# A change to a kernel

A Trainium2 kernel in raw Bass. Each change is traced through the code before it is run; then its result is given, and at the end why.

## The inputs

From the reference program:

~~~python
kernel_name = 'mk_hybrid_d1_jaxref_r8_a42d21'
~~~

The reference program's inputs, by name, type and shape:

~~~text
L0_attn_a_u: float32 [16, 256, 128]
L0_attn_a_W_in: float32 [548, 128]
L0_attn_a_conv_w: float32 [288, 1, 4]
L0_attn_a_conv_b: float32 [288]
L0_attn_a_dt_bias: float32 [4]
L0_attn_a_A_log: float32 [4]
L0_attn_a_D: float32 [4]
L0_attn_a_norm_w: float32 [256]
L0_attn_a_W_out: float32 [128, 256]
L0_attn_b_Win: float32 [512, 128]
L0_attn_b_A_log: float32 [256, 16]
L0_attn_b_WB: float32 [16, 128]
L0_attn_b_WC: float32 [16, 128]
L0_attn_b_Wdt: float32 [256, 128]
L0_attn_b_bdt: float32 [256]
L0_attn_b_dt_bias: float32 [256]
L0_attn_b_gamma: float32 [256]
L0_attn_b_beta: float32 [256]
L0_attn_b_Wout: float32 [128, 256]
L0_ffn_wqkv: float32 [2, 128, 1536]
L0_ffn_q_scale: float32 [2, 64]
L0_ffn_k_scale: float32 [2, 64]
L0_ffn_wo: float32 [2, 512, 128]
L0_ffn_ln_g: float32 [2, 128]
L0_ffn_ln_b: float32 [2, 128]
L0_ffn_w1: float32 [2, 128, 682]
L0_ffn_b1: float32 [2, 682]
L0_ffn_w2: float32 [2, 341, 128]
L0_ffn_b2: float32 [2, 128]
~~~

## The kernel

This version passes the check below. Parts that the changes do not touch are left out, as marked.

~~~python
import numpy as np
import concourse.bass as bass
from concourse import mybir
from contextlib import ExitStack
D, SEQ, BATCH = 128, 256, 16
NT = 2 * SEQ
PAIRS = BATCH // 2
NTOK = BATCH * SEQ
HEADS, DH, WINDOW, DEPTH = 8, 64, 64, 2
INNER = HEADS * DH
HID = 341
HID_TILES = [(0, 128), (128, 128), (256, HID - 256)]
DI = 256
NS = 16
# ... lines 15 to 23 left out
    at, out = 0, {}
# ... lines 25 to 28 left out
FIRST, N_FIRST = layout([
# ... lines 30 to 34 left out
REST, N_REST = layout(
# ... lines 36 to 39 left out
BF, N_BF = layout([("ident16", 128), ("band", 256), ("causal", 384), ("sel", 32 * 128)])
def program(nc, x_in, first_in, rest_in, bf_in, out):
# ... lines 42 to 44 left out
    with ctx:
# ... lines 46 to 49 left out
        X = sb("X", [128, NTOK])
        first = sb("first", [128, N_FIRST])
        rest = sb("rest", [128, N_REST])
        tabs16 = sb("tabs16", [128, N_BF], bf16)
        def F(name, a=0, b=None, p=128):
            at, n = FIRST[name]
            return first[0:p, at + a:at + (n if b is None else b)]
        def W(name, a=0, b=None, p0=0, p=128):
            at, n = REST[name]
            return rest[p0:p, at + a:at + (n if b is None else b)]
# ... lines 60 to 76 left out
        psum = ctx.enter_context(nc.psum_tensor("psum", [128, 8, 512], f32))
        bank = [psum[:, k, :] for k in range(8)]
        STAT = bank[7]
# ... lines 80 to 82 left out
        LRS2 = sb("LRS2", [128, NT])
        CEN2 = sb("CEN2", [128, NT])
        LSQ2 = sb("LSQ2", [128, NT])
# ... lines 86 to 94 left out
        eps_col = sb("eps_col", [128, 1])
        unscale_col = sb("unscale_col", [128, 1])
        a_exp = sb("a_exp", [128, 16])
        sg_bias = sb("sg_bias", [128, 2 * NS])
        th_bias = sb("th_bias", [128, 2 * NS])
        dt_bias_b = sb("dt_bias_b", [128, 2])
        out_bias_b = sb("out_bias_b", [128, 1])
        tab = sb("tab", [128, DEPTH, 2, 4, DH])
        b1f = sb("b1f", [128, DEPTH, 6])
        in_first = sem("in_first")
        in_x = sem("in_x")
        in_rest = sem("in_rest")
        pre_a = sem("pre_a")
        pre_aexp = sem("pre_aexp")
        pre_ps = sem("pre_ps")
        pre_b = sem("pre_b")
        ZS = shared("ssd", [128, 2, NT])
        Y = shared("ssd", [128, 2, NT])
        YS = shared("ssd", [128, 2, NT])
# ... lines 114 to 120 left out
        SEG_BANK, Y_BANK, CB_BANK, X_BANK = (bank[0], bank[1]), (bank[2], bank[3]), bank[4], (bank[6], bank[5])
# ... lines 122 to 124 left out
        XN = shared("ssd", [128, 2, SEQ + CONV - 1])
# ... lines 126 to 137 left out
        a_xt = sem("a_xt")
# ... lines 139 to 147 left out
        a_yd = sem("a_yd")
# ... lines 149 to 151 left out
        a_log = sem("a_log")
# ... lines 153 to 155 left out
        a_x = sem("a_x")
        SLOTS = DEPTH * PAIRS
        R = shared("layers", [128, NTOK])
        QKT = [shared("layers", [128, 8, NT]) for _ in range(2)]
        VT = [shared("layers", [128, 6, INNER]) for _ in range(2)]
        OT = [shared("layers", [128, 4, NT]) for _ in range(2)]
# ... lines 162 to 175 left out
        GE = shared("layers", [128, 3, NT])
        S_BANK, P_BANK, O_BANK = (bank[0], bank[1]), bank[2], bank[0][:, 256:512]
# ... lines 178 to 217 left out
        inner, outer = Norm("fi"), Norm("fo")
# ... lines 219 to 232 left out
        HS = shared("mamba", [128, DEEP, NT])
        CS = shared("mamba", [128, 2, NT])
# ... lines 235 to 240 stand in the diff
        m_rg = sem("m_rg")
        m_ab = sem("m_ab")
# ... lines 243 to 252 left out
        m_zs = sem("m_zs")
# ... lines 254 to 270 left out
        m_g = sem("m_g")
        m_mean = sem("m_mean")
        m_cen = sem("m_cen")
        m_sq = sem("m_sq")
        m_var = sem("m_var")
        m_log = sem("m_log")
        m_rs = sem("m_rs")
        m_n = sem("m_n")
        m_out = sem("m_out")
        m_x = sem("m_x")
# ... lines 281 to 283 left out
        class Slot:
            def __init__(self, eng, ph, i, j, last=None):
                self.eng, self.ph, self.i, self.j = eng, ph, i, j
                last = j if last is None else last
                self.looped = not isinstance(i, int)
                self.post = 1 <= j and last <= SLOTS
                self.pre = -1 <= j and last <= SLOTS - 2
                self.ahead = last + 2 < SLOTS
                self.outer = last + 2 < PAIRS
                self.last = last
            def has(self, m):
                return 0 <= self.j + m and self.last + m < SLOTS
            def side(self, m=0):
                return (self.j + m) % 2
            def layer(self, m):
                assert (self.j + m) // PAIRS == (self.last + m) // PAIRS
                return (self.j + m) // PAIRS
            def tokens(self, m):
                at = (self.j + m) % PAIRS * NT
                return bass.ds(self.i * (2 * NT) + at, NT) if self.looped else slice(at, at + NT)
            def wait_ge(self, semaphore, per, n, slot=0):
                self.count(semaphore, 2 * per, per * (SLOTS * self.ph + self.j + slot) + n)
            def wait_pair(self, semaphore, slot):
                self.count(semaphore, 2, PAIRS * self.ph + (self.j + slot) % PAIRS + 1)
            def count(self, semaphore, per_turn, const):
                if not self.looped:
                    if const > 0:
                        self.eng.wait_ge(semaphore, const)
                else:
                    assert const > 0
                    self.eng.wait_ge(semaphore, self.i * per_turn + const)
            def heads(self, g):
# ... lines 316 to 322 stand in the diff
                    slot(Slot(eng, ph, i, j, j + 2))
            for n in range(6, PAIRS + 1):
                slot(Slot(eng, ph, 0, n))
            with eng.Fori(0, PAIRS // 2 - 2) as i:
                for j in (PAIRS + 1, PAIRS + 2):
                    slot(Slot(eng, ph, i, j, j + PAIRS - 6))
            for n in range(SLOTS - 3, SLOTS + 1):
                slot(Slot(eng, ph, 0, n))
        class Turn:
            def __init__(self, eng, i, j):
                self.eng, self.i, self.j = eng, i, j
                self.looped = not isinstance(i, int)
                self.states = 0 <= j < PAIRS
# ... lines 336 to 341 stand in the diff
                    assert const > 0
                    self.eng.wait_ge(semaphore, self.i * (2 * per) + const)
                elif const > 0:
                    self.eng.wait_ge(semaphore, const)
            def tokens(self, m):
                at = (self.j + m) * NT
                return bass.ds(self.i * (2 * NT) + at, NT) if self.looped else slice(at, at + NT)
        def pairs(eng, turn):
            turn(Turn(eng, 0, -1))
            turn(Turn(eng, 0, 0))
            with eng.Fori(0, PAIRS // 2 - 1) as i:
# ... lines 353 to 366 stand in the diff
            h -= behind + FIRST_ITEM
            m, h = (1, h) if h >= 0 else (0, h + 8 * SPACING)
# ... lines 369 to 371 left out
        def _(sp_):
            sp_.dma_start(first[:, :], first_in).then_inc(in_first, 16)
            sp_.dma_start(X[:, :], x_in).then_inc(in_x, 16)
            sp_.dma_start(tabs16[:, :], bf_in).then_inc(in_first, 16)
            sp_.dma_start(rest[:, :], rest_in).then_inc(in_rest, 16)
# ... lines 377 to 392 left out
        def _(pool):
            pool.wait_ge(in_first, 32)
            def pool_heads(t):
# ... lines 396 to 400 left out
            def decays(t):
                t.wait_ge(a_adt, 1, 1)
                for q in range(8):
                    b, h = divmod(q, SSD_HEADS)
                    t.wait_ge(a_seg, 8, q - 1)
                    a = adt[:, t.j % 2, :].rearrange("p (b t h) -> p b t h", b=2, t=2)[:, b, :, h:h + 1]
                    nc.gpsimd.tensor_tensor(AM[:, q % 2, 0:2, :], F("strict").rearrange("p (t s) -> p t s", t=2),
# ... lines 408 to 414 stand in the diff
            def scaled(k, m, n):
                k.wait_ge(f_rope, 8, n + 1, slot=m)
                k.wait_ge(f_sr, 8, n + 1, slot=m)
                heads = CQ[:, n % 2, :].rearrange("p (h d) -> p h d", d=DH)
                nc.gpsimd.tensor_tensor(heads, heads, SR[:, n % 2, :].unsqueeze(2).to_broadcast([128, HEADS, DH]),
# ... lines 420 to 426 left out
            def square_centred(wait, norm, centred, square):
                wait(norm.cen)
                nc.gpsimd.tensor_tensor(square, centred, centred, ALU.mult).then_inc(norm.sq, 1)
            def pool_slot(k):
# ... lines 431 to 434 left out
                for g in range(8):
# ... lines 436 to 441 left out
                    if k.outer and g == 0:
                        square_centred(outer_at, outer, CEN2[:, :], LSQ2[:, :])
                    if k.post and g == 2:
# ... lines 445 to 451 stand in the diff
                t.wait_ge(m_cs, NS, s + 1)
                t.wait_ge(m_hs, STEPS, k + 1)
# ... lines 454 to 462 left out
            def pool_turn(t):
                for k in range(STEPS):
                    if t.states:
                        if k >= 2:
# ... lines 467 to 472 stand in the diff
                        t.wait_ge(m_ln, 1, 1, pair=1)
                        t.wait_ge(m_lost, 1, 1, pair=1)
                        nc.gpsimd.tensor_tensor(LV[:, :, :], LV[:, :, :], AV[:, :, :], ALU.subtract).then_inc(m_l1p, 1)
                    if k == 18:
                        t.wait_ge(m_l1p, 1, 1, pair=1)
                        t.wait_ge(m_max, 2, 2, pair=1)
                        nc.gpsimd.tensor_tensor(LV[:, :, :], LV[:, :, :], PV[:, :, :], ALU.add).then_inc(m_dt, 1)
# ... lines 480 to 484 left out
                for late in range(2):
                    if t.after:
                        weighted_input(t, late, pair=1)
# ... lines 488 to 494 stand in the diff
            mm = nc.tensor.matmul
            pe.wait_ge(in_first, 32)
# ... lines 497 to 534 left out
            def a_pe_beginning(t, h):
                if h == 2:
                    t.wait_ge(ln_out, 1, 1, pair=1)
                    t.wait_ge(a_xt, 4, 4)
                    for tt in range(4):
                        b, tile = divmod(tt, 2)
                        last = mm(X_BANK[1][:, 4 * tt:4 * tt + 4], XN[:, b, 3 + 128 * tile:131 + 128 * tile],
# ... lines 542 to 555 left out
                elif h in (14, 15):
                    part = h - 14
                    t.wait_ge(a_act, 6, 5 + part, pair=1)
                    for tt in (2 * part, 2 * part + 1):
                        for k in range(2):
                            at = 256 * (tt % 2) + 128 * k
                            last = nc.tensor.transpose(X_BANK[1 - part][:, at:at + 128],
                                                       XA[(t.j + 1) % 2][:, k, 128 * tt:128 * tt + 128], F("ident"))
                    last.then_inc(a_xtp, 1)
            def a_pe_ending(t, h):
                if h in (4, 5):
                    half = h - 4
# ... lines 568 to 581 stand in the diff
                for h in range(16):
                    if t.states and h % 2 == 0:
# ... lines 584 to 590 left out
                    if t.before:
                        a_pe_ending(t, h)
                    if t.after:
# ... lines 594 to 616 stand in the diff
                if j == 0:
                    k.wait_ge(f_qkt, 8, 4 * b + 4, slot=m)
            def scores(k, m, g):
# ... lines 620 to 623 left out
                for tile in range(2):
                    cols = slice(128 * tile, 128 * tile + 128)
                    for window in range(2):
                        at = first_key + 128 * tile + 64 * window
                        seen = first_key + (64 + 64 * window if tile else 0)
                        for s, rows in halves:
                            last = mm(s[64 * window:64 * window + 64, cols], q[rows, at:at + 64], key[rows, seen:seen + 128],
# ... lines 631 to 633 left out
            def flip(k, m, g):
                k.wait_ge(f_rp, 8, g + 1, slot=m)
                k.wait_ge(f_pta, 8, g, slot=m)
                for r in range(2):
                    for tile in range(2):
                        at = 256 * r + 128 * tile
                        last = nc.tensor.transpose(P_BANK[:, at:at + 128],
                                                   P[:, 2 * (g % 2) + r, 128 * tile:128 * tile + 128], F("ident"))
                last.then_inc(f_ptp, 1)
            def weigh(k, m, g, following):
# ... lines 644 to 655 left out
                for r, (o, head, pt) in enumerate(halves):
                    if r and following:
                        wait_scores(k, *following)
                    last = mm(o[:, 192:256], v[:, 2 * b + 1, head], pt[:, 192:256], start=True, stop=True)
                last.then_inc(f_pv, 1)
            def out_projection(k, half):
# ... lines 662 to 666 left out
                for j in (2 * half, 2 * half + 1):
                    last = mm(STAT, W(f"wo{l}", 128 * j, 128 * j + 128), OT[k.side(-1)][:, j, :], start=j == 0, stop=j == 3)
# ... lines 669 to 676 left out
            def hidden(k, half, m, done):
                at, size = HID_TILES[m]
# ... lines 679 to 698 left out
            def down_projection(k, m):
                size = HID_TILES[m][1]
                k.wait_ge(f_ga, 3, max(m, 1) + 1, slot=-1)
                last = mm(STAT, W(f"w2{k.layer(-1)}", 128 * m, 128 * m + 128, p=size), GE[0:size, m, :],
# ... lines 703 to 716 stand in the diff
                    k.wait_ge(f_h, 1, 1, slot=m)
                k.wait_ge(f_prod, 8, n - 1, slot=m)
                mm(QK_BANK[n % 2], HA[k.side(m)][:, 128 * tt:128 * tt + 128],
                   W(f"wqkv{k.layer(m)}", INNER * part, INNER * part + INNER), start=True, stop=True).then_inc(f_pj, 1)
            def project_v(k, tt):
# ... lines 722 to 728 left out
                mm(V_BANK, HA[k.side(1)][:, 128 * tt:128 * tt + 128], W(f"wqkv{k.layer(1)}", 2 * INNER, 3 * INNER),
                   start=True, stop=True).then_inc(f_vp, 1)
            def to_features(k, m, n):
# ... lines 732 to 734 left out
                for c in range(4):
# ... lines 736 to 742 stand in the diff
                    outer_var(k)
# ... lines 744 to 768 left out
            def pe_slot(k):
                for g in range(8):
                    if k.heads(g - 1):
                        if k.heads(g + 1):
                            k.wait_ge(f_nb, 16, 2 * k.heads(g + 1)[1] + 1, slot=k.heads(g + 1)[0])
# ... lines 774 to 779 stand in the diff
                        flip(k, *k.heads(g))
                    for h in range(4 * g, 4 * g + 4):
# ... lines 782 to 787 stand in the diff
                mm(dst, T16("sel", 128 * column, 128 * column + 128, p=96), BS[(t.j + pair) % 2][:, :],
                   start=True, stop=True).then_inc(done, 1)
# ... lines 790 to 793 left out
                spread(t, k // 2, B_BANK[k % 2], m_bb, pair)
# ... lines 795 to 818 stand in the diff
                    mm(SIDE, F("mean128"), X[:, t.tokens(1)], start=True, stop=True).then_inc(ln_mean, 1)
                elif k == 4:
                    pe_wait_ln(t, ln_sq)
                    mm(SIDE, F("mean128"), LSQ[:, :], start=True, stop=True).then_inc(ln_var, 1)
                elif k in (9, 10):
# ... lines 824 to 826 left out
                    else:
                        t.wait_ge(m_log, 1, 1, pair=-1)
# ... lines 829 to 852 left out
            def pe_turn(t):
                if t.states:
                    spread_c(t, 1)
                for k in range(STEPS):
# ... lines 857 to 861 left out
                    if t.before:
# ... lines 863 to 868 stand in the diff
                    spread_b(t, 0, pair=1)
                    spread_c(t, 0, pair=1)
                    spread_b(t, 1, pair=1)
                if t.states:
# ... lines 873 to 879 stand in the diff
            A = nc.scalar.activation
            EXP_LN = "natural_log_exp_and_others"
            nc.scalar.preload_act_table_set(EXP_LN)
# ... lines 883 to 885 left out
            def a_act_ending(t, h):
                if h == 2:
                    for half in range(2):
                        t.wait_ge(a_yg, 2, half + 1, pair=-1)
# ... lines 890 to 896 stand in the diff
                if h == 15:
                    t.wait_ge(ln_var, 1, 1, pair=2)
                    A(LLOG[:, :], STAT, ACT.Ln, bias=eps_col[:, :]).then_inc(ln_log, 1)
                    t.wait_ge(ln_log, 1, 1, pair=2)
                    A(LRS[:, :], LLOG[:, :], ACT.Exp, scale=-0.5).then_inc(ln_rs, 1)
            def a_act_beginning(t, h):
# ... lines 903 to 911 left out
                elif h == 12:
# ... lines 913 to 915 left out
                    for k, dst in enumerate((BA, CA)):
                        t.wait_ge(a_cv, 4, 4, pair=1)
                        rows = slice(32 * k, 32 * k + NS)
                        A(dst[side][:, :], BCT[rows, :, :].rearrange("p b t -> p (b t)"), ACT.Silu,
                          bias=F("a_convb_bc")[rows, :]).then_inc(a_act, 1)
# ... lines 921 to 924 left out
            def a_act_turn(t):
                for h in range(16):
# ... lines 927 to 931 left out
                    if t.before:
                        a_act_ending(t, h)
                    if t.after:
# ... lines 935 to 943 stand in the diff
                A(p[:, 0:128], p[:, 0:128], ACT.Exp, bias=NB[:, s, r, 0:1], scale=-1.0, accum_out=LS[:, s, r, 0:1])
                A(p[:, 128:256], p[:, 128:256], ACT.Exp, bias=NB[:, s, r, 1:2], scale=-1.0,
# ... lines 946 to 950 left out
            def inverse_root(norm, wait, variance, root):
                wait(norm.var)
                A(root, variance, ACT.Ln, bias=eps_col[:, :]).then_inc(norm.log, 1)
                wait(norm.log)
                A(root, root, ACT.Exp, scale=-0.5).then_inc(norm.rs, 1)
            def gelus(k):
                for m, (at, size) in enumerate(HID_TILES):
                    k.wait_ge(f_g, 3, m + 1, slot=-1)
                    A(GE[0:size, m, :], HID_BANK[1][m][0:size, :], ACT.Gelu,
                      bias=b1f[0:size, k.layer(-1), 3 + m:4 + m]).then_inc(f_ge, 1)
# ... lines 961 to 968 left out
            def norms(k, m, n):
                k.wait_ge(f_ss, 8, n + 1, slot=m)
                A(SL[:, n % 2, :], SS[:, n % 2, :], ACT.Ln, scale=SS_SCALE).then_inc(f_sl, 1)
                k.wait_ge(f_sl, 8, n + 1, slot=m)
                A(SR[:, n % 2, :], SL[:, n % 2, :], ACT.Exp, bias=unscale_col[:, :], scale=-0.5).then_inc(f_sr, 1)
            def features(k, m, n):
                tt, part = divmod(n, 2)
# ... lines 976 to 982 stand in the diff
                    k.wait_pair(semaphore, 2)
                if k.outer and h == 5:
                    inverse_root(outer, outer_at, STAT, LSQ2[:, :])
                if k.post and h == 14:
                    inverse_root(inner, inner_at, STAT, LSQ[:, :])
# ... lines 988 to 1007 left out
                        act_dense(k, h)
# ... lines 1009 to 1014 stand in the diff
                if k == 7:
                    for half in range(2):
                        t.wait_ge(m_cen, 2, half + 1, pair=-1)
# ... lines 1018 to 1024 stand in the diff
                if k == 5:
                    t.wait_ge(ln_cen, 1, LN_M + 1, pair=1)
                    A(LSQ[:, :], CEN[:, :], ACT.Square).then_inc(ln_sq, 1)
                elif k == 10:
                    t.wait_ge(ln_var, 1, LN_M + 1, pair=1)
                    A(LLOG[:, :], SIDE, ACT.Ln, bias=eps_col[:, :]).then_inc(ln_log, 1)
# ... lines 1031 to 1071 left out
            def act_turn(t):
                for k in range(STEPS):
                    if t.states:
# ... lines 1075 to 1079 left out
                        A(RG[:, k % DEEP, :], d, ACT.Sigmoid, bias=sg_bias[:, c:c + 1], scale=-1.0).then_inc(m_rg, 1)
# ... lines 1081 to 1086 left out
                    if k == 10:
                        nc.scalar.preload_act_table_set(EXP_LN)
                    if t.before:
# ... lines 1090 to 1101 stand in the diff
            v = nc.vector
            TT, TS, STT = v.tensor_tensor, v.tensor_scalar, v.scalar_tensor_tensor
            v.memset(eps_col[:, :], EPS)
# ... lines 1105 to 1115 left out
            for k in range(2):
                last = TS(F("a_wout", 128 * k, 128 * k + 128), F("a_wout", 128 * k, 128 * k + 128),
# ... lines 1118 to 1121 left out
            def a_dve_ending(t, h):
                if h == 0:
                    t.wait_ge(a_y, 8, 8, pair=-1)
                    for k in range(2):
                        STT(Y[:, k, :], XA[(t.j - 1) % 2][:, k, :], F("a_d", k, k + 1), Y_BANK[k], ALU.mult, ALU.add).then_inc(a_yd, 1)
                elif h == 1:
                    for k in range(2):
                        t.wait_ge(a_yd, 2, k + 1, pair=-1)
                        TT(Y[:, k, :], Y[:, k, :], ZA[(t.j - 1) % 2][:, k, :], ALU.mult).then_inc(a_yg, 1)
                elif h == 7:
                    t.wait_ge(a_rs, 1, 1, pair=-1)
                    for k in range(2):
                        t.wait_ge(a_yg, 2, k + 1, pair=-1)
                        TT(Y[:, k, :], Y[:, k, :], LRS2[:, :], ALU.mult).then_inc(a_yn, 1)
# ... lines 1136 to 1142 stand in the diff
                    t.wait_ge(a_cv, 4, i, pair=1)
                    if i == 0:
                        t.wait_ge(a_act, 6, 4)
                        t.wait_ge(a_z, 5, 3, pair=1)
                        TS(BCT[:, :, :], src, F("a_convc", 3, 4, p=48), None, ALU.mult).then_inc(a_cv, 1)
                    else:
                        STT(BCT[:, :, i:], src[:, :, 0:SEQ - i], F("a_convc", 3 - i, 4 - i, p=48), BCT[:, :, i:],
                            ALU.mult, ALU.add).then_inc(a_cv, 1)
# ... lines 1151 to 1168 left out
            def x_times_dt(t):
                for tt in range(4):
                    t.wait_ge(a_xtp, 2, tt // 2 + 1)
                    at = 256 * (tt % 2)
# ... lines 1173 to 1208 left out
            def a_dve_turn(t):
                for h in range(16):
# ... lines 1211 to 1214 left out
                    if t.states and h % 2 == 0:
# ... lines 1216 to 1221 left out
                        TT(MM[:, q % 4, :], LM[:, q % 2, :], CBM[:, q // 4, :], ALU.mult).then_inc(a_mm, 1)
                    if t.before:
                        a_dve_ending(t, h)
                    if t.after and h:
# ... lines 1226 to 1254 stand in the diff
                   src[64:128, :].rearrange("p (b t) -> p b t", b=2)[:, :, 0:SEQ - 1], 1.0, None, ALU.mult).then_inc(done, 1)
            def maxima(k, m, g, r):
                p, s = P[:, 2 * (g % 2) + r, :], g % 2
                v.tensor_tensor_reduce(p[:, 0:128], S_BANK[r][:, 0:128], T16("band", 0, 128), -1.0, 3e38,
                                       ALU.add, ALU.min, NB[:, s, r, 0:1])
                v.tensor_tensor_reduce(p[:, 128:256], S_BANK[r][:, 128:256], T16("band", 128, 256), -1.0, 3e38,
                                       ALU.add, ALU.min, NB[:, s, r, 1:2]).then_inc(f_nb, 1)
# ... lines 1262 to 1286 left out
            def centre(norm, wait, src, mean, dst):
                wait(norm.mean)
                TT(dst, src, mean, ALU.subtract).then_inc(norm.cen, 1)
            def normalise(norm, wait, centred, root, dst):
                wait(norm.rs)
                wait(norm.cen)
                TT(dst, centred, root, ALU.mult).then_inc(norm.out, 1)
            def gated(k, m):
                size = HID_TILES[m][1]
# ... lines 1296 to 1298 left out
            def after_feed_forward(k):
# ... lines 1300 to 1302 left out
                if k.layer(-1) == DEPTH - 1:
                    k.wait_ge(f_r2, 1, 1, slot=-1)
                    xs = X[:, k.tokens(-1)]
                    TT(xs, xs, r, ALU.add).then_inc(f_x, 1)
            def shift_ahead(k):
                if k.layer(2):
                    k.wait_ge(f_r2, 1, 1, slot=2 - PAIRS)
                else:
                    k.wait_pair(outer.out, 2)
# ... lines 1312 to 1317 stand in the diff
                k.wait_ge(f_xp, 8, n - 1, slot=m)
                x = QK_BANK[part].rearrange("p (h r d) -> p h r d", h=HEADS, r=2)
                t = tab[:, k.layer(m), tt % 2, :, :]
                TT(CQ[:, part, :].rearrange("p (h d) -> p h d", h=HEADS), QK_BANK[part].rearrange("p (h d) -> p h d", h=HEADS),
                   t[:, part, :].unsqueeze(1).to_broadcast([128, HEADS, DH]), ALU.mult)
                clipped(k, m, n)
                y = SQN[:, part, :].rearrange("p (h r d) -> p h r d", h=HEADS, r=2)
                for r in range(2):
                    sin = t[:, 2 + part, 32 * r:32 * r + 32].unsqueeze(1).to_broadcast([128, HEADS, 32])
                    last = TT(y[:, :, r, :], x[:, :, 1 - r, :], sin, ALU.mult)
                last.then_inc(f_prod, 1)
            def sums(k, m, n):
                k.wait_ge(f_sq, 8, n + 1, slot=m)
                k.wait_ge(f_sl, 8, n - 1, slot=m)
                v.reduce_sum(SM[:, n % 2, :], SQN[:, n % 2, :].rearrange("p (h d) -> p h d", d=DH), AX.X).then_inc(f_sm, 1)
# ... lines 1333 to 1339 stand in the diff
                    k.wait_pair(semaphore, 2)
                if k.ahead and h == 19:
                    shift_ahead(k)
                if k.outer and h == 2:
                    centre(outer, outer_at, X[:, k.tokens(2)], STAT, CEN2[:, :])
                if k.outer and h == 7:
# ... lines 1346 to 1363 left out
            def dve_slot(k):
                for g in range(8):
# ... lines 1366 to 1379 left out
                    dve_dense(k, 4 * g + 2)
# ... lines 1381 to 1386 stand in the diff
            dve.wait_ge(m_az, 1)
            def times_b(t, k):
                t.wait_ge(m_bb, STEPS, k + 1)
                t.wait_ge(m_wu, STEPS, k + 1)
                TT(B_BANK[k % 2], WU[:, k % DEEP, :], B_BANK[k % 2], ALU.mult).then_inc(m_vb, 1)
# ... lines 1392 to 1396 left out
            def times_c(t, k):
# ... lines 1398 to 1400 left out
                TT(PC[:, k % DEEP, :], HS[:, k % DEEP, :], C_BANK[k // 2 % 2], ALU.mult).then_inc(m_pce, 1)
            def dve_ending(t, k):
                if k in (0, 1):
                    t.wait_ge(m_acc, STEPS, STEPS - 1 + k, pair=-1)
                    t.wait_ge(m_zs, 2, k + 1, pair=-1)
                    TT(Y[:, k, :], ZM[(t.j - 1) % 2][:, k, :], ACC_BANK[k], ALU.mult).then_inc(m_g, 1)
                elif k in (3, 4):
# ... lines 1408 to 1414 stand in the diff
                    t.wait_ge(m_cen, 2, half + 1, pair=-1)
                    TT(Y[:, half, :], Y[:, half, :], LRS2[:, :], ALU.mult).then_inc(m_n, 1)
# ... lines 1417 to 1423 stand in the diff
                    TT(CEN[:, :], X[:, t.tokens(1)], SIDE, ALU.subtract).then_inc(ln_cen, 1)
                elif k == 9:
# ... lines 1426 to 1429 left out
                    TT(HN[:, :], CEN[:, :], LRS[:, :], ALU.mult).then_inc(ln_out, 1)
# ... lines 1431 to 1457 left out
            def dve_turn(t):
                if t.states:
                    times_b(t, 0)
                for k in range(STEPS):
# ... lines 1462 to 1466 left out
                            times_c(t, k)
                    if t.before:
# ... lines 1469 to 1476 stand in the diff
    one = np.ones((128, 128), np.float32)
    le = (p[:, None] <= p[None, :]).astype(np.float32)
    strict = (p[:, None] > p[None, :]).astype(np.float32)
    half = np.arange(0, DH, 2, dtype=np.float32)
    inv_freq = (1.0 / 10000.0 ** (half / DH)).astype(np.float32)
    t = np.arange(SEQ, dtype=np.float32)
# ... lines 1483 to 1490 left out
    rotary = np.stack(kinds, 1).reshape(2, 128, 4 * DH).transpose(1, 0, 2).reshape(128, 2 * 4 * DH)
# ... lines 1492 to 1509 left out
    for name, (at, n) in sizes.items():
# ... lines 1511 to 1513 left out
def kernel(**inputs):
# ... lines 1515 to 1520 left out
    A = {k[10:]: a for k, a in g.items() if k.startswith("L0_attn_a_")}
# ... lines 1522 to 1525 left out
    f.update({
# ... lines 1527 to 1529 left out
        "a_dtb": np.tile(A["dt_bias"][None, :], (128, 4)), "a_alog": np.tile(A["A_log"][None, :], (128, 4)),
# ... lines 1531 to 1533 left out
        b1 = np.zeros((2, 3 * 128), np.float32)
# ... lines 1535 to 1556 left out
~~~

## The check

Each version is built for the chip and then run in the instruction-level simulator with its race detector on. The run must end, and the outputs must be finite and agree with the reference within bounds. A version can fail by a data race, a semaphore race, a deadlock, NaN or inf, wrong values, a read of memory that it has not written, or a refusal by the build. The simulator fills memory that was never written with NaN and refuses most reads of bytes that still belong to an earlier tile. The race detector takes semaphore waits and drains, with what follows from them, as order. Queue order serves between TensorE's matmuls and transposes, except in the row-tile case below; on another engine it does not order a compute instruction's write after an earlier compute instruction's read, whatever the distance. It also counts as data races, when nothing orders them, two engines on one PSUM bank and 32-partition quadrant, reads included; two matmuls from different row tiles of one tiling mode into one bank and quadrant; and two Pool instructions in which different Q7 cores both read or both write the same 16 partitions, the cores being counted from each operand's start partition. A wait on an engine's compute instruction covers its earlier compute instructions. Most reads of SBUF or PSUM bytes last written under another tensor's name are refused, padding included.

## Change 1, to the kernel above

~~~diff
--- before.py
+++ after.py
@@ -235,6 +235,7 @@
         PC = shared("mamba", [128, DEEP, NT])
         B_BANK, C_BANK, ACC_BANK = (bank[0], bank[2]), (bank[1], bank[3]), (bank[4], bank[5])
         SIDE = bank[6]
+        CLOSE = bank[1]
         STEPS = 2 * NS
         m_bb = sem("m_bb")
         m_bc = sem("m_bc")
@@ -316,7 +317,7 @@
                 m, g = g // 8, g % 8
                 return (m, g) if self.has(m) else None
         def passes(eng, ph, slot):
-            for n in (-2, -1, 0, 1):
+            for n in (-1, 0, 1):
                 slot(Slot(eng, ph, 0, n))
             with eng.Fori(0, 2) as i:
                 for j in (2, 3):
@@ -336,6 +337,8 @@
                 self.before = 1 <= j
                 self.after = -1 <= j < PAIRS - 1
                 self.ahead = j < PAIRS - 2
+                self.final = j == PAIRS - 1
+                self.stat = CLOSE if j == PAIRS else STAT
             def wait_ge(self, semaphore, per, n, pair=0):
                 const = per * (self.j + pair) + n
                 if self.looped:
@@ -353,14 +356,13 @@
                 for j in (1, 2):
                     turn(Turn(eng, i, j))
             turn(Turn(eng, 0, PAIRS - 1))
-            turn(Turn(eng, 0, PAIRS))
         def staged(eng, turn):
             for j in (-2, -1, 0):
                 turn(Turn(eng, 0, j))
             with eng.Fori(0, PAIRS // 2 - 2) as i:
                 for j in (1, 2):
                     turn(Turn(eng, i, j))
-            for j in range(PAIRS - 3, PAIRS + 1):
+            for j in range(PAIRS - 3, PAIRS):
                 turn(Turn(eng, 0, j))
         FIRST_ITEM, SPACING = 2, 4
         def item(k, h, behind):
@@ -408,7 +410,6 @@
                                             a.to_broadcast([128, 2, 128]), ALU.mult)
                     nc.gpsimd.tensor_tensor(AM[:, q % 2, 2, :], F("ones"), a[:, 1, :].to_broadcast([128, 128]),
                                             ALU.mult).then_inc(a_am, 1)
-            staged(pool, pool_heads)
             def rotated(k, m, n):
                 k.wait_ge(f_prod, 8, n + 1, slot=m)
                 nc.gpsimd.tensor_tensor(CQ[:, n % 2, :], CQ[:, n % 2, :], SQN[:, n % 2, :], ALU.add).then_inc(f_rope, 1)
@@ -445,7 +446,12 @@
                         square_centred(inner_at, inner, CEN[:, :], LSQ[:, :])
             def layers_pool(ph):
                 passes(pool, ph, pool_slot)
-            pool.wait_ge(a_x, PAIRS)
+            def square_first(ph):
+                first = Slot(pool, ph, 0, -2)
+                square_centred(lambda semaphore: first.wait_pair(semaphore, 2), outer, CEN2[:, :], LSQ2[:, :])
+            staged(pool, pool_heads)
+            square_first(0)
+            pool.wait_ge(a_yd, 2 * PAIRS)
             layers_pool(0)
             def odd_times_c(t, s):
                 k = 2 * s + 1
@@ -467,6 +473,8 @@
                             weighted_input(t, k)
                         if k % 2 == 0 and k >= 4:
                             odd_times_c(t, k // 2 - 2)
+                    if t.final and k == 5:
+                        square_first(1)
                     if not t.after:
                         continue
                     if k == 16:
@@ -488,7 +496,7 @@
                     if t.states:
                         odd_times_c(t, NS - 2 + late)
             pairs(pool, pool_turn)
-            pool.wait_ge(m_x, PAIRS)
+            pool.wait_ge(m_g, 2 * PAIRS)
             layers_pool(1)
         @block.tensor
         def _(pe):
@@ -568,14 +576,14 @@
                     t.wait_ge(a_ysq, 2, half + 1, pair=-1)
                     if half == 0:
                         t.wait_ge(ln_log, 1, min(1, PAIRS - 1 - t.j), pair=1)
-                    last = mm(STAT, F("mean256"), YS[:, half, :], start=half == 0, stop=half == 1)
+                    last = mm(t.stat, F("mean256"), YS[:, half, :], start=half == 0, stop=half == 1)
                     if half:
                         last.then_inc(a_ms, 1)
                 elif h in (8, 9):
                     half = h - 8
                     t.wait_ge(a_yn, 2, half + 1, pair=-1)
                     t.wait_ge(a_log, 1, 1, pair=-1)
-                    last = mm(STAT, F("a_wout", 128 * half, 128 * half + 128), Y[:, half, :], start=half == 0, stop=half == 1)
+                    last = mm(t.stat, F("a_wout", 128 * half, 128 * half + 128), Y[:, half, :], start=half == 0, stop=half == 1)
                     if half:
                         last.then_inc(a_out, 1)
             def a_pe_turn(t):
@@ -594,23 +602,12 @@
                         a_pe_beginning(t, h)
                     if t.ahead:
                         a_pe_norm(t, h)
+                    if t.final:
+                        a_pe_final(t, h)
                     if t.states and h in (5, 9, 13):
                         heads_out(t, h // 4 - 1)
                 if t.states:
                     heads_out(t, 3)
-            staged(pe, a_pe_turn)
-            pe.wait_ge(in_rest, 16)
-            pe.wait_ge(a_x, PAIRS)
-            for l in range(DEPTH):
-                for g in range(2):
-                    for m, (at, size) in enumerate(HID_TILES):
-                        mm(bank[0][0:size, 8 * l + 3 * g + m:8 * l + 3 * g + m + 1],
-                           W(f"w1{l}", HID * g + at, HID * g + at + size), W(f"lb{l}"), start=True, stop=True)
-            for k in range(2):
-                last = mm(bank[0][:, 16:17], W("b_wout", 128 * k, 128 * k + 128), W("b_beta", k, k + 1),
-                          start=k == 0, stop=k == 1)
-            last.then_inc(pre_ps, 1)
-            pe.wait_ge(pre_b, 1)
             def wait_scores(k, m, g):
                 b, j = divmod(g, 4)
                 k.wait_ge(f_nb, 16, 2 * g, slot=m)
@@ -703,14 +700,14 @@
                           start=m == 0, stop=m == 2)
                 if m == 2:
                     last.then_inc(f_ff, 1)
-            def outer_mean(k):
+            def outer_mean(k, stat=STAT):
                 if k.j > -2:
                     k.wait_pair(outer.log, 1)
                 k.wait_ge(f_r2, 1, 1, slot=-2)
-                mm(STAT, F("mean128"), X[:, k.tokens(2)], start=True, stop=True).then_inc(outer.mean, 1)
-            def outer_var(k):
+                mm(stat, F("mean128"), X[:, k.tokens(2)], start=True, stop=True).then_inc(outer.mean, 1)
+            def outer_var(k, stat=STAT):
                 k.wait_pair(outer.sq, 2)
-                mm(STAT, F("mean128"), LSQ2[:, :], start=True, stop=True).then_inc(outer.var, 1)
+                mm(stat, F("mean128"), LSQ2[:, :], start=True, stop=True).then_inc(outer.var, 1)
             def project(k, m, n):
                 tt, part = divmod(n, 2)
                 if n == 0:
@@ -736,7 +733,39 @@
                     last = nc.tensor.transpose(T_BANK[:, 128 * c:128 * c + 128],
                                                CQ[:, part, 128 * c:128 * c + 128], F("ident"))
                 last.then_inc(f_xp, 1)
+            def small_sums(l):
+                for g in range(2):
+                    for m, (at, size) in enumerate(HID_TILES):
+                        mm(X_BANK[1][0:size, 8 * l + 3 * g + m:8 * l + 3 * g + m + 1],
+                           W(f"w1{l}", HID * g + at, HID * g + at + size), W(f"lb{l}"), start=True, stop=True)
+            def a_pe_final(t, h):
+                first = Slot(pe, 0, 0, -2)
+                if h == 2:
+                    t.wait_ge(a_xt, 4, 4)
+                    pe.wait_ge(a_x, 1)
+                    outer_mean(first, X_BANK[0])
+                elif h in (6, 10):
+                    pe.wait_ge(in_rest, 16)
+                    small_sums((h - 6) // 4)
+                elif h == 7:
+                    outer_var(first, X_BANK[0])
+                elif h == 11:
+                    for k in range(2):
+                        last = mm(X_BANK[1][:, 16:17], W("b_wout", 128 * k, 128 * k + 128), W("b_beta", k, k + 1),
+                                  start=k == 0, stop=k == 1)
+                    last.then_inc(pre_ps, 1)
+            def pe_closing(k, h):
+                if k.ph:
+                    at = {3: 1, 4: 2, 8: 5, 9: 6, 15: 13, 16: 14}
+                    if h in at:
+                        pe_ending(Turn(pe, 0, PAIRS), at[h])
+                else:
+                    at = {5: 4, 6: 5, 13: 8, 14: 9}
+                    if h in at:
+                        a_pe_ending(Turn(pe, 0, PAIRS), at[h])
             def pe_dense(k, h):
+                if k.j == -1:
+                    pe_closing(k, h)
                 if k.outer and h == 1:
                     outer_mean(k)
                 if k.outer and h == 4:
@@ -774,6 +803,8 @@
                         weigh(k, *k.heads(g - 1), k.heads(g + 2))
                     elif k.heads(g + 2):
                         wait_scores(k, *k.heads(g + 2))
+                    if k.j == -1 and g == 6:
+                        pe.wait_ge(m_x if k.ph else a_x, PAIRS)
                     if k.heads(g + 2):
                         scores(k, *k.heads(g + 2))
                     if k.heads(g):
@@ -782,6 +813,9 @@
                         pe_dense(k, h)
             def layers_pe(ph):
                 passes(pe, ph, pe_slot)
+            staged(pe, a_pe_turn)
+            pe.wait_ge(a_yd, 2 * PAIRS)
+            pe.wait_ge(pre_b, 1)
             layers_pe(0)
             pe.wait_ge(f_x, PAIRS)
             def spread(t, column, dst, done, pair):
@@ -795,24 +829,24 @@
             def spread_c(t, s, pair=0):
                 t.wait_ge(m_pce, NS, s - 1, pair=pair)
                 spread(t, NS + s, C_BANK[s % 2], m_bc, pair)
-            def half_sum(k, weight, source, done):
-                last = mm(STAT, weight(k), source[:, k, :], start=k == 0, stop=k == 1)
+            def half_sum(stat, k, weight, source, done):
+                last = mm(stat, weight(k), source[:, k, :], start=k == 0, stop=k == 1)
                 if k:
                     last.then_inc(done, 1)
             def pe_ending(t, k):
                 if k in (1, 2):
                     t.wait_ge(m_g, 2, k, pair=-1)
-                    half_sum(k - 1, lambda half: F("mean256"), Y, m_mean)
+                    half_sum(t.stat, k - 1, lambda half: F("mean256"), Y, m_mean)
                 elif k in (5, 6):
                     t.wait_ge(m_sq, 2, k - 4, pair=-1)
                     t.wait_ge(m_cen, 2, 2, pair=-1)
-                    half_sum(k - 5, lambda half: F("mean256"), YS, m_var)
+                    half_sum(t.stat, k - 5, lambda half: F("mean256"), YS, m_var)
                 elif k in (13, 14):
                     t.wait_ge(m_n, 2, k - 12, pair=-1)
                     if t.after and k == 13:
                         t.wait_ge(m_abs, 2, 2, pair=1)
                         t.wait_ge(m_max, 2, 2, pair=1)
-                    half_sum(k - 13, lambda half: W("b_wout", 128 * half, 128 * half + 128), Y, m_out)
+                    half_sum(t.stat, k - 13, lambda half: W("b_wout", 128 * half, 128 * half + 128), Y, m_out)
             def pe_beginning(t, k):
                 if k == 1:
                     t.wait_ge(m_zs, 2, 2)
@@ -863,6 +897,11 @@
                         pe_ending(t, k)
                     if t.after:
                         pe_beginning(t, k)
+                    if t.final and k == 1:
+                        t.wait_ge(m_zs, 2, 2)
+                        outer_mean(Slot(pe, 1, 0, -2), SIDE)
+                    if t.final and k == 7:
+                        outer_var(Slot(pe, 1, 0, -2), SIDE)
                     if t.states and 2 <= k < STEPS - 1:
                         accumulate(t, k - 2)
                 if t.after:
@@ -873,7 +912,7 @@
                     for k in range(STEPS - 3, STEPS):
                         accumulate(t, k)
             pairs(pe, pe_turn)
-            pe.wait_ge(m_x, PAIRS)
+            pe.wait_ge(m_g, 2 * PAIRS)
             layers_pe(1)
         @block.scalar
         def _(act):
@@ -890,7 +929,7 @@
                         A(YS[:, half, :], Y[:, half, :], ACT.Square).then_inc(a_ysq, 1)
                 elif h == 6:
                     t.wait_ge(a_ms, 1, 1, pair=-1)
-                    A(LRS2[:, :], STAT, ACT.Ln, bias=eps_col[:, :]).then_inc(a_log, 1)
+                    A(LRS2[:, :], t.stat, ACT.Ln, bias=eps_col[:, :]).then_inc(a_log, 1)
                     t.wait_ge(a_log, 1, 1, pair=-1)
                     A(LRS2[:, :], LRS2[:, :], ACT.Exp, scale=-0.5).then_inc(a_rs, 1)
             def a_act_norm(t, h):
@@ -935,9 +974,8 @@
                         a_act_beginning(t, h)
                     if t.ahead:
                         a_act_norm(t, h)
-            nc.scalar.preload_act_table_set(EXP_LN)
-            staged(act, a_act_turn)
-            act.wait_ge(pre_b, 1)
+                    if t.final and h == 10:
+                        root_first(0, X_BANK[0])
             def exponentials(k, m, g, r):
                 p, s = P[:, 2 * (g % 2) + r, :], g % 2
                 k.wait_ge(f_nb, 16, 2 * g + r + 1, slot=m)
@@ -976,7 +1014,21 @@
                 k.wait_ge(f_xp, 8, n + 1, slot=m)
                 A(QKT[k.side(m)][:, 4 * part:4 * part + 4, 128 * tt:128 * tt + 128],
                   T_BANK.rearrange("p (c t) -> p c t", t=128), ACT.Copy).then_inc(f_qkt, 1)
+            def root_first(ph, variance):
+                first = Slot(act, ph, 0, -2)
+                inverse_root(outer, lambda semaphore: first.wait_pair(semaphore, 2), variance, LSQ2[:, :])
+            def act_closing(k, h):
+                if k.ph:
+                    at = {5: 7, 9: 10}
+                    if h in at:
+                        act_ending(Turn(act, 0, PAIRS), at[h])
+                else:
+                    at = {0: 2, 8: 6}
+                    if h in at:
+                        a_act_ending(Turn(act, 0, PAIRS), at[h])
             def act_dense(k, h):
+                if k.j == -1:
+                    act_closing(k, h)
                 def inner_at(semaphore):
                     k.wait_ge(semaphore, 1, 1, slot=-1)
                 def outer_at(semaphore):
@@ -1009,6 +1061,10 @@
             def layers_act(ph):
                 nc.scalar.preload_act_table_set(EXP_LN)
                 passes(act, ph, act_slot)
+            nc.scalar.preload_act_table_set(EXP_LN)
+            staged(act, a_act_turn)
+            act.wait_ge(a_yd, 2 * PAIRS)
+            act.wait_ge(pre_b, 1)
             layers_act(0)
             SIG_TANH = "sigmoid_and_others"
             def act_ending(t, k):
@@ -1018,7 +1074,7 @@
                         A(YS[:, half, :], Y[:, half, :], ACT.Square).then_inc(m_sq, 1)
                 elif k == 10:
                     t.wait_ge(m_var, 1, 1, pair=-1)
-                    A(LRS2[:, :], STAT, ACT.Ln, bias=eps_col[:, :]).then_inc(m_log, 1)
+                    A(LRS2[:, :], t.stat, ACT.Ln, bias=eps_col[:, :]).then_inc(m_log, 1)
                     t.wait_ge(m_log, 1, 1, pair=-1)
                     A(LRS2[:, :], LRS2[:, :], ACT.Exp, scale=-0.5).then_inc(m_rs, 1)
             def act_beginning(t, k):
@@ -1090,12 +1146,14 @@
                         act_ending(t, k)
                     if t.after:
                         act_beginning(t, k)
+                    if t.final and k == 10:
+                        root_first(1, SIDE)
                     if k == 10:
                         nc.scalar.preload_act_table_set(SIG_TANH)
                 if t.states:
                     copy_c(t, NS - 1)
             pairs(act, act_turn)
-            nc.scalar.preload_act_table_set(EXP_LN)
+            act.wait_ge(m_g, 2 * PAIRS)
             layers_act(1)
         @block.vector
         def _(dve):
@@ -1136,7 +1194,7 @@
                 elif h == 10:
                     xs = X[:, t.tokens(-1)]
                     t.wait_ge(a_out, 1, 1, pair=-1)
-                    TT(xs, xs, STAT, ALU.add).then_inc(a_x, 1)
+                    TT(xs, xs, t.stat, ALU.add).then_inc(a_x, 1)
             def conv_bc(t, taps):
                 src = pair(X_BANK[0][0:48, :])
                 for i in taps:
@@ -1226,29 +1284,8 @@
                         a_dve_beginning(t, h)
                     if t.ahead:
                         a_dve_norm(t, h)
-            staged(dve, a_dve_turn)
-            dve.wait_ge(a_x, PAIRS)
-            dve.wait_ge(in_rest, 16)
-            dve.wait_ge(pre_ps, 1)
-            for l in range(DEPTH):
-                for g in range(2):
-                    for m, (at, size) in enumerate(HID_TILES):
-                        c = 3 * g + m
-                        TT(b1f[0:size, l, c:c + 1], bank[0][0:size, 8 * l + c:8 * l + c + 1],
-                           W(f"b1{l}", c, c + 1, p=size), ALU.add)
-                TS(W(f"w1{l}"), W(f"w1{l}"), W(f"lg{l}"), None, ALU.mult)
-                for t in range(2):
-                    TT(tab[:, l, t, :, :].rearrange("p a d -> p (a d)"), W("rotary", 4 * DH * t, 4 * DH * t + 4 * DH),
-                       W(f"qks{l}"), ALU.mult)
-            v.tensor_copy(out_bias_b[:, :], bank[0][:, 16:17])
-            for k in range(2):
-                TS(W("b_wout", 128 * k, 128 * k + 128), W("b_wout", 128 * k, 128 * k + 128), W("b_gamma", k, k + 1),
-                   None, ALU.mult)
-            TT(dt_bias_b[:, :], W("b_bdt"), W("b_dtb"), ALU.add)
-            TS(sg_bias[:, :], W("b_alog"), -1.0, float(np.log(2.0)), ALU.mult, ALU.add)
-            TS(th_bias[:, :], W("b_alog"), -0.5, float(0.5 * np.log(2.0)), ALU.mult, ALU.add).then_inc(pre_b, 1)
-            dve.wait_ge(pre_b, 1)
-            dve.wait_ge(a_x, PAIRS)
+                    if t.final:
+                        a_dve_final(t, h)
             def shifted(src, dst, done):
                 TS(dst[0:64, :], src[0:64, :], 1.0, None, ALU.mult)
                 TS(dst[64:128, :].rearrange("p (b t) -> p b t", b=2)[:, :, 1:],
@@ -1312,6 +1349,51 @@
                 k.wait_ge(f_pj, 8, 8)
                 k.wait_ge(f_vp, 4, 4)
                 shifted(R[:, k.tokens(2)], HA[k.side(2)], f_h)
+            def centre_first(ph, mean):
+                first = Slot(dve, ph, 0, -2)
+                centre(outer, lambda semaphore: first.wait_pair(semaphore, 2), X[:, first.tokens(2)], mean, CEN2[:, :])
+            def normalise_first(ph):
+                first = Slot(dve, ph, 0, -2)
+                normalise(outer, lambda semaphore: first.wait_pair(semaphore, 2), CEN2[:, :], LSQ2[:, :],
+                          R[:, first.tokens(2)])
+                shift_ahead(first)
+            def layer_weights(l):
+                for g in range(2):
+                    for m, (at, size) in enumerate(HID_TILES):
+                        c = 3 * g + m
+                        TT(b1f[0:size, l, c:c + 1], X_BANK[1][0:size, 8 * l + c:8 * l + c + 1],
+                           W(f"b1{l}", c, c + 1, p=size), ALU.add)
+                TS(W(f"w1{l}"), W(f"w1{l}"), W(f"lg{l}"), None, ALU.mult)
+            def layer_tables(l):
+                for t in range(2):
+                    TT(tab[:, l, t, :, :].rearrange("p a d -> p (a d)"), W("rotary", 4 * DH * t, 4 * DH * t + 4 * DH),
+                       W(f"qks{l}"), ALU.mult)
+            def scan_weights():
+                v.tensor_copy(out_bias_b[:, :], X_BANK[1][:, 16:17])
+                for k in range(2):
+                    TS(W("b_wout", 128 * k, 128 * k + 128), W("b_wout", 128 * k, 128 * k + 128), W("b_gamma", k, k + 1),
+                       None, ALU.mult)
+            def scan_biases():
+                TT(dt_bias_b[:, :], W("b_bdt"), W("b_dtb"), ALU.add)
+                TS(sg_bias[:, :], W("b_alog"), -1.0, float(np.log(2.0)), ALU.mult, ALU.add)
+                TS(th_bias[:, :], W("b_alog"), -0.5, float(0.5 * np.log(2.0)), ALU.mult, ALU.add).then_inc(pre_b, 1)
+            def a_dve_final(t, h):
+                if h == 3:
+                    dve.wait_ge(in_rest, 16)
+                    layer_tables(0)
+                elif h == 4:
+                    centre_first(0, X_BANK[0])
+                elif h == 5:
+                    layer_tables(1)
+                elif h == 12:
+                    normalise_first(0)
+                elif h == 13:
+                    dve.wait_ge(pre_ps, 1)
+                    layer_weights(0)
+                elif h == 15:
+                    layer_weights(1)
+                    scan_weights()
+                    scan_biases()
             def products(k, m, n):
                 tt, part = divmod(n, 2)
                 k.wait_ge(f_sq, 8, n + 1, slot=m)
@@ -1333,7 +1415,18 @@
             def clipped(k, m, n):
                 k.wait_ge(f_sm, 8, n + 1, slot=m)
                 TS(SS[:, n % 2, :], SM[:, n % 2, :], SS_CLIP, None, ALU.max).then_inc(f_ss, 1)
+            def dve_closing(k, h):
+                if k.ph:
+                    at = {4: (3, 4), 12: (9, 10), 18: (16,)}
+                    for step in at.get(h, ()):
+                        dve_ending(Turn(dve, 0, PAIRS), step)
+                else:
+                    at = {10: (7,), 16: (10,)}
+                    for step in at.get(h, ()):
+                        a_dve_ending(Turn(dve, 0, PAIRS), step)
             def dve_dense(k, h):
+                if k.j == -1:
+                    dve_closing(k, h)
                 def inner_at(semaphore):
                     k.wait_ge(semaphore, 1, 1, slot=-1)
                 def outer_at(semaphore):
@@ -1381,6 +1474,11 @@
                     dve_dense(k, 4 * g + 3)
             def layers_dve(ph):
                 passes(dve, ph, dve_slot)
+            staged(dve, a_dve_turn)
+            for h in (0, 1):
+                a_dve_ending(Turn(dve, 0, PAIRS), h)
+            dve.wait_ge(a_yd, 2 * PAIRS)
+            dve.wait_ge(pre_b, 1)
             layers_dve(0)
             dve.wait_ge(f_x, PAIRS)
             v.memset(AB[:, :, :].rearrange("p k (b t) -> p (k b) t", b=2)[:, :, 0:1], 0.0).then_inc(m_az, 1)
@@ -1408,7 +1506,7 @@
                     half = k - 3
                     t.wait_ge(m_mean, 1, 1, pair=-1)
                     t.wait_ge(m_g, 2, half + 1, pair=-1)
-                    TT(Y[:, half, :], Y[:, half, :], STAT, ALU.subtract).then_inc(m_cen, 1)
+                    TT(Y[:, half, :], Y[:, half, :], t.stat, ALU.subtract).then_inc(m_cen, 1)
                 elif k in (9, 10):
                     half = k - 9
                     t.wait_ge(m_rs, 1, 1, pair=-1)
@@ -1417,7 +1515,7 @@
                 elif k == 16:
                     xs = X[:, t.tokens(-1)]
                     t.wait_ge(m_out, 1, 1, pair=-1)
-                    STT(xs, STAT, out_bias_b[:, :], xs, ALU.add, ALU.add).then_inc(m_x, 1)
+                    STT(xs, t.stat, out_bias_b[:, :], xs, ALU.add, ALU.add).then_inc(m_x, 1)
             def dve_beginning(t, k):
                 if k == 3:
                     t.wait_ge(ln_mean, 1, LN_M + 1, pair=1)
@@ -1469,8 +1567,14 @@
                         dve_ending(t, k)
                     if t.after:
                         dve_beginning(t, k)
+                    if t.final and k == 3:
+                        centre_first(1, SIDE)
+                    if t.final and k == 13:
+                        normalise_first(1)
             pairs(dve, dve_turn)
-            dve.wait_ge(m_x, PAIRS)
+            for k in (0, 1):
+                dve_ending(Turn(dve, 0, PAIRS), k)
+            dve.wait_ge(m_g, 2 * PAIRS)
             layers_dve(1)
 def shape_tables():
     p = np.arange(128)
~~~

### Trace

1. The hunks, in order.
 - `CLOSE = bank[1]` is new.
 - `passes` drops slot -2. `Turn` gains `final` (j == 7) and `stat` (CLOSE for j == 8, else STAT). `pairs` and `staged` drop turn 8.
 - Pool: `staged(pool, pool_heads)` moves down and is followed by `square_first(0)`, then a wait on `a_yd` 16. `square_first(1)` goes inside `pool_turn` at k == 5.
 - TensorE: endings use `t.stat`. `a_pe_final` puts the mean and variance in X_BANK[0] (bank 6) and the small sums in X_BANK[1] (bank 5). `pe_closing` runs in slot -1, with a guard on `a_x` or `m_x` at g == 6. In mamba's final turn, SIDE takes the mean at k 1 and the variance at k 7.
 - ScalarE: `root_first` at h 10 or k 10, and `act_closing`.
 - VectorE: `a_dve_final` takes centre, normalise and weight preparation. `dve_closing` is new, and endings 0 and 1 run before the layers.

2. Slot -2 removal. For j = -2, `has(m)` needs -2 + m >= 0, so only m = 2 work exists: outer mean, centre, square, variance, root, normalise and `shift_ahead`. `heads(g+2)` reaches m = 1 at most, giving pair -1. Each of these seven has a `*_first` or `outer_*` replacement. `wait_pair(semaphore, 2)` gives 8*ph + 0 + 1, so 1 in phase 0 and 9 in phase 1. The set is complete.

3. Is X ready for the early mean? Phase 0 has `pe.wait_ge(a_x, 1)`, which covers pair 0. In phase 1, `pe_ending(t, 1)` at turn 7 has already waited `m_g` 2*6+1 = 13. That VectorE instruction follows `m_x` of pair 0 on its engine, and a wait covers earlier ones. `f_r2` needs 16-2-2+1 = 13 in phase 1, long met. Closed.

4. Bank 6 and bank 5 in the ssd final turn. `t.wait_ge(a_xt, 4, 4)` is 4*7+4 = 32, so `x_times_dt` has read both banks for pair 7. `after` is false at j 7, so no new `a_pe_beginning` writes them. The variance overwrites the mean only after `outer.sq`, which follows `outer.cen`. The small sums are read after `pre_ps`, and `w1` and `b_wout` are scaled only after that wait. Their hazards close.

5. Closing in slot -1, phase 0. `a_pe_ending(Turn 8, 4)` waits `ln_log` at 1*(8+1) + min(1, -1) = 8, the number of pairs, so it is reachable. ScalarE writes YS at h 0 after `a_yg` 15 and 16, which the two VectorE endings before the layers supply. TensorE writes CLOSE at h 5,6 and 13,14. ScalarE reads it at h 8, VectorE at h 16. The first scores into bank 1 come at g == 6, behind `pe.wait_ge(... a_x, PAIRS)`. QK_BANK, V_BANK and T_BANK are left out, so their distance from bank 1 cannot be confirmed. The offsets that `shared` gives R against Y and YS are also left out.

6. Mamba final turn, waits. TensorE k 1 gives the mean, VectorE k 3 centres, Pool k 5 squares, TensorE k 7 gives the variance, ScalarE k 10 the root (after the EXP_LN preload, before SIG_TANH), VectorE k 13 normalises. Pool reaches its square while TensorE is still in early steps, because the call sits inside the step loop. No cycle appears in the printed lines.

7. Ssd final turn, the same chain. TensorE at h 7 runs `outer_var(first, X_BANK[0])`, whose first line is `k.wait_pair(outer.sq, 2)`, that is `outer.sq` >= 1. The only producer is `square_first(0)` on Pool. Where does it stand in Pool's queue? The order is `staged(pool, pool_heads)` and then `square_first(0)`. Every decay of pair 7 is therefore issued ahead of the square.

8. What does Pool need to finish pair 7? `decays` has `t.wait_ge(a_seg, 8, q - 1)`, i.e. 8*7 + q - 1:
 - q 0: 55
 - q 4: 59
 - q 5: 60
 - q 6: 61
 - q 7: 62
 AM is double-buffered (`q % 2`), so the wait protects the segment product that reads AM two items back. Pool cannot pass q 7 until six segment items of pair 7 are done.

9. When does TensorE issue those items? The body of its block is left out, but its head is `for h in range(16): if t.states and h % 2 == 0:`. That is eight even steps for the eight q of a pair, in the turn of that pair. VectorE has the same guard around `MM[:, q % 4, :]`. The output calls agree: `heads_out(t, h // 4 - 1)` at h 5, 9, 13 and one after the loop. With q = h//2, q 0,1 are issued at h 0,2 and used at h 5; q 6,7 at h 12,14 and used at the end. So at h 7 items q 0..3 have been issued, from h 0, 2, 4, 6, and `a_seg` can reach 56 + 4 = 60.

10. Could TensorE run ahead? A lead of two items would put q 5 at h 6 and allow 62. Carried across turns, it would need items of pair j+1 to be issued in turn j, but the guard is `t.states` of turn j alone, and pair 0's first two would need turn -1, where `states` is false. The unseen body could only shift this with separate code; the printed guard and the `heads_out` times speak for q = h//2. A lead of one gives 61 and still fails at q 7.

11. Following it out. Pool passes q 5 (60) and stops at q 6, needing 61. TensorE stops at h 7 on `outer.sq` >= 1, with item q 4 queued behind it at h 8. Pool's square lies behind q 6 and q 7. VectorE has supplied `outer.cen` at h 4, so it is not the missing party. ScalarE at h 10 and VectorE at h 12 wait further down the chain. Neither TensorE nor Pool can move: a cycle. Queue order on each engine fixes it, so timing does not matter.

12. Did the old code have this cycle? There, slot -2's square and variance both followed the whole ssd phase on both engines. Only the TensorE half moved into turn 7. In mamba both halves moved (step 6). The asymmetry is real.

13. Weighing. The certain candidate is the cycle of steps 7 to 11, met in the ssd final turn, before any layer slot or closing on CLOSE. Unprinted offsets and banks come later and show no fault by themselves. The one reservation is the left-out body of the segment block. The forecast is that the run stops, with TensorE waiting for Pool's square and Pool waiting for TensorE's fifth segment item.

Verdict before the run: it deadlocks (chance of passing: 17 in 100).

### Result

The version deadlocked.

~~~text
DeadlockException: Deadlock detected!
simulate(): machine quiescent with 12 timeline(s) still parked — deadlock:
  Core 0: PE waits for PL, PL waits for PE.
  The program has branches, so an instruction said to be still to come may never run.
  Core 0: PE is stuck at I-3858 (Matmult, kernel.py:710): fo_sq (Sem187) is 0 and must be >= 1. PL I-514 (TensorTensor, kernel.py:430) would add 1, but comes 2 instructions after I-511, where PL is stuck; 11 more instructions would add to it.
  Core 0: PL is stuck at I-511 (TensorTensor, kernel.py:409): a_seg (Sem128) is 61 and must be >= 62. PE I-3864 (Matmult, kernel.py:514) would add 1, but comes 5 instructions after I-3858, where PE is stuck; 2 more instructions would add to it.
  Core 0: SP is stuck at I-57 (DMACopy, kernel.py:382): f_v (Sem173) is 0 and must be >= 2. ACT I-13364 (Activation, kernel.py:1006) would add 1, but comes 13 instructions after I-13342, where ACT is stuck; 95 more instructions would add to it.
  Core 0: DVE is stuck at I-19831 (EventSemaphore, just before kernel.py:1280): a_lm (Sem129) is 61 and must be >= 62. ACT I-13343 (Activation, kernel.py:970) would add 1, but comes 1 instruction after I-13342, where ACT is stuck; 2 more instructions wou
~~~

## Trying a fix

Step 11 found this cycle; step 10's lead of one fits the count. PE I-3858 is h 7's variance, wanting fo_sq 1. PL I-511 is q 7, wanting a_seg 62 against 61. PE must issue the sixth item, likely at h 8, before the variance, hence h 9.

~~~diff
--- before.py
+++ after.py
@@ -748,5 +748,5 @@
                     pe.wait_ge(in_rest, 16)
                     small_sums((h - 6) // 4)
-                elif h == 7:
+                elif h == 9:
                     outer_var(first, X_BANK[0])
                 elif h == 11:
~~~

At h 9 the sixth item stands ahead of the variance, so a_seg reaches 62, Pool finishes q 7 and squares. ScalarE's root at h 10 and VectorE's normalise at h 12 still follow. X_BANK[0] gains no other printed writer. Nothing after h 9 feeds Pool's square. The larger risk is hidden so far: the left-out offsets of R against the scan buffers, and the banks used beside CLOSE in slot -1. Chance of passing: 66 in 100.

The patched version passed the check.

The run confirms that the variance at h 9 ends this cycle and that no hidden fault follows in the simulator; the patched version was not run on a chip. It cures the fault and keeps the variance inside turn 7. "PE must issue the sixth item" holds only while the square stays behind q 7. "Likely at h 8" is a guess at left-out lines; the message puts that item behind h 7's variance, and the pass puts it ahead of h 9's.

## Why change 1 failed

A wait may stand in one engine's queue only if the work it waits for needs nothing queued behind it. The printed queues and the message decide this. Before the change the variance of slot -2 came after TensorE's whole ssd phase, so no segment item stood behind it. A chip would hang too: the Trainium skill's page on debugging hangs names unsatisfiable semaphore waits as a cause.

The trace in hindsight. The forecast was right, by the right cause. Steps 7 and 8 decided it: the square behind every decay, against a variance wait at h 7. Step 7's "only producer" is too strong: the message counts 11 more instructions that would add to it, though the square's is the first.

Step 9 is false in "`a_seg` can reach 56 + 4 = 60": it reached 61, 56 + 5, so the item of q 4 had been issued as well as "items q 0..3". Step 11 is false in "stops at q 6, needing 61" and "with item q 4 queued behind it": Pool stopped at q 7, needing 62, with q 5's item behind. Step 11 is also false in "VectorE at h 12": the message has VectorE stuck on `a_lm` >= 62, so it had not reached the wait of `normalise_first(0)`. "ScalarE at h 10" does not mean the root: the message puts ScalarE one instruction before its next add to `a_lm`, so it is not at the root's `Ln`, which the root's `Exp` would follow. Step 13's "fifth segment item" is the sixth.

Steps 9 and 10 guessed at the left-out segment body. Step 10's fallback, "A lead of one gives 61 and still fails at q 7", is what occurred. The patched version's pass settles step 5's open banks and offsets for the simulator only.

To carry over. When a chain across engines is moved into an earlier loop turn, find where each link stands in its own engine's queue, and count what the waiting engine has issued against what the producer needs before it reaches its link. A link may stay where it was, as the square does in the patch, if that count suffices.
